# A change to a kernel

A Trainium2 kernel in raw Bass. Each change is traced through the code before it is run; then its result is given, and at the end why.

## The inputs

From the reference program:

~~~python
kernel_name = 'mk_conv_attn_hybrid_d2_conv_nhwc768_r4_fec9df'
~~~

The reference program's inputs, by name, type and shape:

~~~text
x: float32 [4, 16, 16, 192]
L0_conv_gate_w: float32 [8, 192]
L0_conv_fc1_w: float32 [8, 512, 192]
L0_conv_fc1_b: float32 [8, 512]
L0_conv_fc2_w: float32 [8, 192, 512]
L0_conv_fc2_b: float32 [8, 192]
L0_conv_w1_w: float32 [512, 192]
L0_conv_w1_b: float32 [512]
L0_conv_w3_w: float32 [512, 192]
L0_conv_w3_b: float32 [512]
L0_conv_w2_w: float32 [192, 512]
L0_conv_w2_b: float32 [192]
L1_attn_w_qkv: float32 [576, 192]
L1_attn_w_out: float32 [192, 192]
L1_attn_b_out: float32 [192]
L1_ffn_w_gate: float32 [192, 16]
L1_ffn_expert_bias: float32 [16]
L1_ffn_wg: float32 [16, 192, 384]
L1_ffn_wu: float32 [16, 192, 384]
L1_ffn_wd: float32 [16, 384, 192]
L1_ffn_swg: float32 [192, 384]
L1_ffn_swu: float32 [192, 384]
L1_ffn_swd: float32 [384, 192]
~~~

## The kernel

This version passes the check below. Parts that the changes do not touch are left out, as marked.

~~~python
from contextlib import ExitStack
import numpy as np
import concourse.bass as bass
from concourse import mybir
ALU = mybir.AluOpType
ACT = mybir.ActivationFunctionType
AXX = mybir.AxisListType.X
F32 = mybir.dt.float32
F32R = mybir.dt.float32r
I32 = mybir.dt.int32
U32 = mybir.dt.uint32
P = 128
IMAGES, TOKENS_IMG = 4, 256
T = IMAGES * TOKENS_IMG
NT = T // P
C = 192
CH = 96
NCH = C // CH
# ... lines 19 to 22 left out
HC = HEADS // HPC
QKC = 2 * HC
HALF = T // 2
TOPK = 2
E0, I0 = 8, 512
E1, I1 = 16, 384
NB0 = TOPK * T // P + E0 - 1
NB1 = TOPK * T // P + E1 - 1
EMPTY_ROW = 8192
C_IDENT = 0
# ... lines 33 to 42 left out
def constants():
# ... lines 44 to 53 left out
    c[:, C_BLK:C_BLK + NB1 + 1] = P * np.arange(NB1 + 1)[None, :]
    e = np.arange(E1)
    c[:E1, C_SUBT:C_SUBT + NT * E1] = np.tile(e[:, None] < e[None, :], (1, NT))
    c[:, C_SUM:C_SUM + HPC] = n[:, None] == n[None, 0:HPC] * HG + D
    c[:, C_LOW] = -1.0 * (n % HG >= D)
    return c
# ... lines 60 to 66 stand in the diff
        self.gap_exp = sem(f"L{n}_gap_exp")
        self.before_ready = sem(f"L{n}_before_ready")
# ... lines 69 to 73 left out
        self.expert_ready = sem(f"L{n}_expert_ready")
        self.in_blk_ready = sem(f"L{n}_in_blk_ready")
# ... lines 76 to 90 stand in the diff
        self.up_ps = sem(f"L{n}_up_ps")
        self.gate_act = sem(f"L{n}_gate_act")
        self.hid_ready = sem(f"L{n}_hid_ready")
        self.hid_t_ps = sem(f"L{n}_hid_t_ps")
        self.hid_t_ready = sem(f"L{n}_hid_t_ready")
        self.y_ps = sem(f"L{n}_y_ps")
# ... lines 97 to 103 stand in the diff
            return ctx.enter_context(nc.sbuf_tensor(name, shape, dt))
        def sem(name):
            return ctx.enter_context(nc.semaphore(name))
        bank = ctx.enter_context(nc.psum_tensor("bank", [P, 8, 512], F32))
        xn_rows = [nc.dram_tensor(f"xn_rows{l}", [T, C], F32).ap() for l in range(2)]
        y_rows = [nc.dram_tensor(f"y_rows{l}", [TOPK * T, C], F32).ap() for l in range(2)]
        def by_tile(ap):
            return ap.rearrange("(j p) c -> p j c", p=P)
        const = sb("const", [P, C_ALL])
        ident = const[:, C_IDENT:C_IDENT + P]
# ... lines 114 to 121 left out
        ones = sb("ones", [P, P])
        with nc.sbuf_tensor("w_first", [P, E1 * NCH * 2 * I1], F32) as w_first:
# ... lines 124 to 160 left out
        def w_parts(k, c, m):
            o = NCH * QKC * P + k * C if c is None else (k * QKC + c) * P
            return w_high[:, o:o + m], w_low[:, o:o + m]
        w_second = sb("w_second", [P, E1 * (I1 // P) * C])
        fc2 = w_second[:, 0:E0 * (I0 // P) * C]
# ... lines 166 to 172 stand in the diff
            with nc.sbuf_tensor("xn_low", [P, NCH, T], F32R) as xn_low:
                pass
        at_place = sb("at_place", [P, TOPK * NT, P], F32R)
        in_blk = sb("in_blk", [P, TOPK * NT, NB1 + 1], F32R)
        eq_blk = sb("eq_blk", [P, TOPK * NT, NB1 + 1])
        TABLES = TOPK * NT * (P + 2 * (NB1 + 1))
        sb("behind_tables", [P, 4096 - TABLES])
        def scratch_at(o, *dims):
            n = int(np.prod(dims))
            ap = scratch[:, o:o + n]
            return ap.rearrange("p (a b) -> p a b", a=dims[0]) if len(dims) == 2 else ap.rearrange(
                "p (a b c) -> p a b c", a=dims[0], b=dims[1])
        x_tok = sb("x_tok", [P, NT, C])
# ... lines 186 to 197 left out
        tok_stats = sb("tok_stats", [P, NT, 6])
        tok_mv = sb("tok_mv", [P, NT, 2])
# ... lines 200 to 206 stand in the diff
        top8 = sb("top8", [P, NT, 8])
        top8i = sb("top8i", [P, NT, 8], U32)
        choice = sb("choice", [P, NT, TOPK])
        gap = sb("gap", [P, NT])
        gap_e = sb("gap_e", [P, NT])
# ... lines 212 to 219 stand in the diff
        count_i = sb("count_i", [E1, 1], I32)
        count_i2 = sb("count_i2", [E1, 1], I32)
# ... lines 222 to 228 stand in the diff
        slot_j = sb("slot_j", [P, 2, TOPK * NT], I32)
        slot_f = sb("slot_f", [P, 2, TOPK * NT])
        empty = sb("empty", [P, NB1 + 1])
        slot_row = sb("slot_row", [P, NB1 + 1], I32)
        slot_tok = sb("slot_tok", [P, NB1 + 1], I32)
        rows = [sb(f"rows{i}", [P, C]) for i in range(2)]
# ... lines 235 to 237 left out
        hid_t = sb("hid_t", [P, I0])
# ... lines 239 to 241 left out
        def y_back_at(ap, tiles):
# ... lines 243 to 250 stand in the diff
        o_inv = sb("o_inv", [P, 2, HPC])
        o_inv_wide = act_h[:, 0:2 * P].rearrange("p (a g d) -> p a g d", a=2, g=HPC)
        q_high = [act_h, hid_t]
        e1 = [scratch_at(1024 * i, 4, TOKENS_IMG) for i in range(3)]
        p2_t = [scratch_at(3072, 4, TOKENS_IMG),
                xn_t_room[:, 0, :].rearrange("p (a b) -> p a b", a=4),
                g_room[:].rearrange("p a (b c) -> p (a b) c", b=2)]
        s_const, s_gate0, s_sh0, s_fc1, s_fc2 = (sem(n) for n in (
# ... lines 259 to 262 left out
        s_qkvw, w_high_ready, w_low_ready, xn_low_ready = (
# ... lines 264 to 270 stand in the diff
        var_ready, std_ready = sem("var_ready"), sem("std_ready")
# ... lines 272 to 277 left out
        for l, (E, NB, I) in enumerate(((E0, NB0, I0), (E1, NB1, I1))):
            layers.append(Layer(l, E, NB, I, (hid0, hid1)[l], sem))
        L0, L1 = layers
# ... lines 281 to 290 left out
        def chained(eng, s):
            n = [0]
            def step(ins):
                n[0] += 1
                ins.then_inc(s, 1)
            def join():
                eng.wait_ge(s, n[0])
            def go(ins):
                step(ins)
                join()
# ... lines 301 to 310 left out
        SUMS_AT = TOKENS_IMG
# ... lines 312 to 331 stand in the diff
                sp.dma_start(x_t[:, k], d["x_t"][:, k]).then_inc(s_x[k], 16)
            sp.dma_start(const[:, 0:C_TRI], d["const"][:, 0:C_TRI]).then_inc(s_const, 16)
            sp.dma_start(gate_w[0][:], d["gate0"]).then_inc(s_gate0, 16)
            sp.dma_start(w13, d["w13"]).then_inc(s_w13, 16)
# ... lines 336 to 347 stand in the diff
            sp.dma_start(wqkv[:, NCH * QKC * P:], d["wv"].rearrange("p k c -> p (k c)")).then_inc(s_qkvw, 16)
            sp.dma_start(gate_w[1][0:CH], d["gate1"]).then_inc(s_gate1, 16)
# ... lines 350 to 370 stand in the diff
                sp.dma_start(wg_up[:, e], d["gate_up"][:, e]).then_inc(s_w1a, 16)
            sp.wait_ge(xn_tok_ready, 2 * NT)
# ... lines 373 to 382 stand in the diff
            pool.wait_ge(L.slots_ready, 1)
            pool.wait_ge(xn_stored, 16 * (L.l + 1))
            def gather(b):
                pool.indirect_dma_start(
                    rows[b % 2][:], None, xn_rows[L.l],
                    bass.IndirectOffsetOnAxis(slot_tok[:, b:b + 1].bitcast(U32), 0),
                    bounds_check=T - 1, oob_is_err=False).then_inc(L.rows_in[b % 2], 16)
            def scatter(b):
                pool.wait_ge(L.y_ready, b + 1)
                pool.indirect_dma_start(
                    y_rows[L.l], bass.IndirectOffsetOnAxis(slot_row[:, b:b + 1].bitcast(U32), 0), y[b % 2][:], None,
                    bounds_check=TOPK * T - 1, oob_is_err=False).then_inc(L.scattered[b % 2], 16)
# ... lines 395 to 399 left out
            for b in range(L.NB):
                scatter(b)
                if b + AHEAD <= L.NB:
                    pool.wait_ge(L.rows_t_ps, b + AHEAD - 1)
# ... lines 404 to 410 stand in the diff
            for n, (ap, v) in enumerate(fills):
# ... lines 412 to 417 stand in the diff
                if c:
                    pool.wait_ge(spread_ps, c)
                nc.gpsimd.tensor_copy(o_inv_wide.rearrange("p a g d -> p (a g) d"),
                                      bc(o_inv[:].rearrange("p a g -> p (a g)"), 2, [P, 2 * HPC, HG])
                                      ).then_inc(wide_ready, 1)
            pool_blocks(pool, L1)
        def tp_bank(which, n):
            return 6 + n % 2 if which == 0 else (1, 2, 6, 7)[n] if which == 1 else (1, 2, 0, 7)[n]
        def act_norm_transposes(act, which, pairs):
            for n in pairs:
                act.wait_ge(tp_ps, which * (NT // 2) + n + 1)
                src = bank[:, tp_bank(which, n), :]
                if which == 0:
                    ins = nc.scalar.copy(xn_tok[:, 2 * n:2 * n + 2, :],
                                         src[:, 0:2 * C].rearrange("p (j c) -> p j c", c=C))
                else:
                    ins = nc.scalar.copy((xn_high if which == 1 else xn_t)[0:CH, :, 2 * n * P:(2 * n + 2) * P],
                                         src[0:CH].rearrange("p (k t) -> p k t", k=NCH))
                ins.then_inc(tp_out, 1)
        def act_std(act, which, half):
            act.wait_ge(var_ready, 2 * which + half)
            tiles = tok_rstd[:, half * NT // 2:(half + 1) * NT // 2]
            nc.scalar.sqrt(tiles, tiles).then_inc(std_ready, 1)
        def act_shared(act, L, s):
            ic = s % L.IC
            act.wait_ge(L.sh_a_ps, s + 1)
            if s >= 2:
                act.wait_ge(L.sh_h_ready, s - 1)
# ... lines 446 to 451 left out
        def act_rows(act, L, b):
            act.wait_ge(L.rows_t_ps, b + 1)
            nc.scalar.copy(rows_t[0:CH], bank[0:CH, 0, 0:NCH * P].rearrange("p (k t) -> p k t", k=NCH)
                           ).then_inc(L.rows_t_ready, 1)
        def act_block(act, L, b):
# ... lines 457 to 459 left out
            else:
                if not isinstance(b, int) or b > 0:
# ... lines 462 to 468 stand in the diff
                act.wait_ge(s_qkvw, 32)
                nc.scalar.copy(w_high, wqkv).then_inc(w_high_ready, 1)
            with act.Fori(0, (L.NB - 1) // 2) as i:
# ... lines 472 to 476 left out
        def _(act):
            act.wait_ge(var_ready, 1)
            nc.scalar.sqrt(grp_rstd[:], grp_rstd[:]).then_inc(std_ready, 1)
            for s in range(2 * L0.IC):
                act_shared(act, L0, s)
                if s == 0:
                    act_norm_transposes(act, 0, range(NT // 2))
# ... lines 484 to 490 stand in the diff
            for n in range(2 * QKC):
                c, half = n % QKC, n // QKC
                if n == SECOND_HALF:
                    act_norm_transposes(act, 1, (2, 3))
# ... lines 495 to 534 left out
            act_norm_transposes(act, 2, (0, 1))
            act_std(act, 2, 1)
            act_shared(act, L1, 0)
            act_norm_transposes(act, 2, (2, 3))
            for s in range(1, 2 * L1.IC):
                act_shared(act, L1, s)
# ... lines 541 to 546 stand in the diff
            step, join, go = chained(dve, dve_c)
            for k in range(NCH):
                dve.wait_ge(s_x[k], 16)
                for img in range(IMAGES):
                    step(v.bn_stats(chan_stats[:, k * IMAGES + img, :],
# ... lines 552 to 559 left out
            v.tensor_tensor(chan_dev[:], chan_dev[:], chan_mv[:, :, 1], ALU.add).then_inc(dev_ready, 1)
# ... lines 561 to 565 left out
            for img in range(IMAGES):
                for k in range(NCH):
                    n = k * IMAGES + img
                    span = slice(img * TOKENS_IMG, (img + 1) * TOKENS_IMG)
                    v.tensor_scalar(xn_t[0:CH, k, span], x_t[:, k, span], grp_mean[:, n:n + 1],
                                    grp_rstd[:, n:n + 1], ALU.subtract, ALU.mult).then_inc(xn_t_ready, 1)
            def route(L, stage):
                E, NBP = L.E, L.NB + 1
                if stage == "top2":
# ... lines 575 to 593 left out
                    for n, back in enumerate((1, 2, 4)):
                        dst = scan[:, n + 1, SCAN_PAD:, 0:E] if n < 2 else before[:, 1:, 0:E]
                        ins = v.tensor_tensor(dst, scan[:, n, SCAN_PAD:, 0:E],
                                              scan[:, n, SCAN_PAD - back:SCAN_PAD - back + NT, 0:E], ALU.add)
                        if n < 2:
                            go(ins)
                    ins.then_inc(L.before_ready, 1)
                elif stage == "weights":
                    dve.wait_ge(L.gap_exp, 1)
# ... lines 603 to 614 stand in the diff
                    go(v.tensor_scalar(count_i2[0:E], count_i[0:E], 7, 7, ALU.arith_shift_right,
                                       ALU.arith_shift_left))
                    go(v.tensor_copy(padded[0:E], count_i2[0:E]))
                    v.tensor_scalar(padded_b[0:E], ones[0:E, :], padded[0:E, 0:1], None, ALU.mult
                                    ).then_inc(L.pads_ready, 1)
                elif stage == "ended":
# ... lines 621 to 633 left out
                elif stage == "expert":
                    dve.wait_ge(L.expert_ps, 1)
                    for g, size in enumerate(L.sizes):
                        v.tensor_scalar(blk_weights[:, g, 0:NBP], bank[0:1, 3, 264:264 + NBP], float(E - 1),
                                        float(size), ALU.min, ALU.mult).then_inc(L.expert_ready, 1)
# ... lines 639 to 644 left out
                elif stage == "places":
                    n = TOPK * NT
                    v.tensor_tensor(at_place[:], bc(iota, 1, [P, n, P]), bc(slot_f[:, 0, :], 2, [P, n, P]),
                                    ALU.is_equal).then_inc(L.at_place_ready, 1)
                elif stage == "slots":
                    dve.wait_ge(L.slots_ps, 1)
                    row = bank[:, 6, 0:NBP]
                    go(v.tensor_scalar(empty[:, 0:NBP], row, 0.0, float(EMPTY_ROW + 1), ALU.is_equal, ALU.mult))
# ... lines 653 to 663 stand in the diff
                dve.wait_ge(L.sh_g_ready, s + 1)
                if L.l and half:
                    dve.wait_ge(xn_stored, 32)
                    dve.wait_ge(tp_ps, NT // 2 * 3)
                dst = L.hid[half][ic]
                if L.l == 0:
                    ins = v.scalar_tensor_tensor(dst, bank[:, 1 + s % 2, :], b13[:, 1, ic:ic + 1],
                                                 g_sh[s % 2][:], ALU.add, ALU.mult)
# ... lines 672 to 697 stand in the diff
                    q = slice(q * qkv_size // 4, (q + 1) * qkv_size // 4)
# ... lines 699 to 703 left out
            def product(L, b):
                dve.wait_ge(L.up_ps, b + 1)
                dve.wait_ge(L.gate_act, b + 1)
                v.tensor_tensor(act_h[:, 0:I1], bank[:, 6, 0:I1], act_g[:], ALU.mult).then_inc(L.hid_ready, 1)
            def result(L, b, u, turn):
# ... lines 709 to 727 stand in the diff
                        b = i * 2 + (u + 3)
                        hid_copy(L, b - 1)
                        if L.l:
                            product(L, b)
                        result(L, b - 1, u, i + 1)
                hid_copy(L, L.NB - 1)
                result(L, L.NB - 1, (L.NB - 1) % 2, (L.NB - 1) // 2)
            def ln_stats(half):
                tiles = range(half * NT // 2, (half + 1) * NT // 2)
                for j in tiles:
                    step(v.bn_stats(tok_stats[:, j, :], x_tok[:, j, :]))
                join()
                for j in tiles:
                    step(v.bn_aggr(tok_mv[:, j, :], tok_stats[:, j, :]))
                join()
                t = slice(tiles[0], tiles[-1] + 1)
                v.tensor_scalar(tok_rstd[:, t], tok_mv[:, t, 1], 1e-5, None, ALU.add).then_inc(var_ready, 1)
            def ln_rows(which, half):
                tiles = range(half * NT // 2, (half + 1) * NT // 2)
                t = slice(tiles[0], tiles[-1] + 1)
                dve.wait_ge(std_ready, 2 * which + half)
                go(v.reciprocal(tok_rstd[:, t], tok_rstd[:, t]))
                for j in tiles:
                    v.tensor_scalar(xn_tok[:, j, :], x_tok[:, j, :], tok_mv[:, j, 0:1], tok_rstd[:, j:j + 1],
                                    ALU.subtract, ALU.mult).then_inc(xn_tok_ready, 1)
            def stage(L, s):
                if isinstance(s, int):
                    shared(L, s)
                else:
                    route(L, s)
# ... lines 758 to 777 stand in the diff
                    xn_low_parts((2, 3))
                span = slice(half * HALF, (half + 1) * HALF)
                dve.wait_ge(high_ready, n + 1)
                if c < HC:
                    ins = v.scalar_tensor_tensor(q_parts[:, c, span], q_high[n % 2][:], minus_low,
                                                 bank[:, n % 6, :], ALU.mult, ALU.add)
# ... lines 784 to 841 left out
            ln_rows(2, 0)
            out_norm(N_CHUNKS - 1)
            residual(IMAGES - 1)
            ln_stats(1)
# ... lines 846 to 858 stand in the diff
                return slice(j * P, (j + 1) * P)
            def route(L, stage):
                E, NBP = L.E, L.NB + 1
                if stage == "count":
                    pe.wait_ge(L.before_ready, 1)
                    pe.matmul(bank[0:E, 3, 256:257], before[:, NT, 0:E], ones[:, 0:1],
                              start=True, stop=True).then_inc(L.count_ps, 1)
                elif stage == "rank":
                    pe.wait_ge(L.pads_ready, 1)
                    pe.wait_ge(s_tables, 16)
                    pe.wait_ge(tp_out, NT // 2)
                    dst = bank[:, 7, 0:NT * E].rearrange("p (j e) -> p j e", e=E)
                    subt = const[0:E, C_SUBT:C_SUBT + NT * E1].rearrange("p (j e) -> p j e", e=E1)[:, :, 0:E]
                    pe.matmul(dst, tri, scan[:, 0, SCAN_PAD:, 0:E], start=True, stop=False)
                    pe.matmul(dst, ones[:], before[:, 0:NT, 0:E], start=False, stop=False)
                    pe.matmul(dst, padded_b[0:E, :], subt, start=False, stop=True)
                    pe.matmul(bank[0:E, 3, 260:261], subt[:, 0, :], padded[0:E, :], start=True, stop=False)
                    pe.matmul(bank[0:E, 3, 260:261], ident[0:E, 0:E], padded[0:E, :], start=False, stop=True
                              ).then_inc(L.rank_ps, 1)
                elif stage == "expert":
                    pe.wait_ge(L.ended_ready, 1)
                    pe.matmul(bank[0:1, 3, 264:264 + NBP], ones[0:E, 0:1], ended[0:E, 0:NBP],
                              start=True, stop=True).then_inc(L.expert_ps, 1)
                elif stage == "slots":
                    n = TOPK * NT
                    pe.wait_ge(L.in_blk_ready, 1)
                    pe.wait_ge(L.at_place_ready, 1)
                    dst = bank[:, 6, 0:NBP]
                    for m in range(n):
# ... lines 888 to 900 stand in the diff
                    kr = rows_k if k == 1 else CH
# ... lines 902 to 905 left out
            def shared(L, s, g):
                half, ic = s // L.IC, s % L.IC
                w = w13 if L.l == 0 else sh1
                bk, done = ((4, L.sh_a_ps), (1, L.sh_c_ps))[g]
                if s >= 2:
                    pe.wait_ge(L.sh_g_ready if g == 0 else L.sh_h_ready, s - 1)
                for k in range(NCH):
                    ins = pe.matmul(bank[:, bk + s % 2, :], w[:, k, g, ic * P:(ic + 1) * P],
                                    xn_t[0:CH, k, half * HALF:(half + 1) * HALF],
                                    start=(k == 0), stop=(k == NCH - 1))
                ins.then_inc(done, 1)
            def out_tile(L, j):
                w = w2 if L.l == 0 else sh1d[:]
                half = j // (NT // 2)
# ... lines 920 to 938 stand in the diff
                    ins = pe.transpose(bank[0:CH, 0, tile(k)], rows[u][:, k * CH:(k + 1) * CH], ident)
                ins.then_inc(L.rows_t_ps, 1)
            def weights(L, b, g):
                tensor, size = (w_first, w_second)[g], L.sizes[g]
                start = pe.value_load(blk_weights[0:1, g, bass.ds(b, 1)], min_val=0, max_val=(L.E - 1) * size)
                def part(rows, o, n):
                    return tensor[0:rows, o:o + (L.E - 1) * size + n][:, bass.ds(start, n)]
                return part
            def first(L, b, w):
                pe.wait_ge(L.rows_t_ready, b + 1)
                if L.l == 0:
                    for k in range(NCH):
                        kr = CH + k
                        ins = pe.matmul(bank[:, 5, :], rows_t[0:kr, k, :], w(kr, k * I0, I0),
                                        start=(k == 0), stop=(k == NCH - 1))
                    ins.then_inc(L.first_ps, 1)
                else:
                    for g, done in enumerate((L.first_ps, L.up_ps)):
                        for k in range(NCH):
                            ins = pe.matmul(bank[:, 5 + g, 0:I1], rows_t[0:CH, k, :], w(CH, (k * 2 + g) * I1, I1),
                                            start=(k == 0), stop=(k == NCH - 1))
                        ins.then_inc(done, 1)
# ... lines 961 to 965 left out
            def second(L, b, w, first_block=False):
                pe.wait_ge(L.hid_t_ready, b + 1)
                if not first_block:
                    pe.wait_ge(L.y_ready, b)
                for ic in range(L.IC):
                    ins = pe.matmul(bank[:, 1, 0:C], hid_t[:, tile(ic)],
                                    w(P, ic * C, C),
# ... lines 973 to 982 stand in the diff
                    pe.wait_ge(s_fc1, 32)
                    pe.wait_ge(s_fc2, 16)
# ... lines 985 to 991 stand in the diff
                rows_transpose(L, 2, 0, 1)
                second(L, 0, weights(L, 0, 1), True)
                hid_transpose(L, 1)
                first(L, 2, weights(L, 2, 0))
                rows_transpose(L, 3, 1, 1)
                second(L, 1, weights(L, 1, 1))
                with pe.Fori(0, (L.NB - 3) // 2) as i:
                    w1 = weights(L, i * 2 + 3, 0)
                    for u in range(2):
                        b = i * 2 + (u + 3)
                        hid_transpose(L, b - 1)
                        first(L, b, w1)
                        w2 = weights(L, b - 1, 1)
                        rows_transpose(L, b + 1, u, i + 2)
                        if u == 0:
                            w1 = weights(L, b + 1, 0)
                        second(L, b - 1, w2)
                hid_transpose(L, L.NB - 1)
                second(L, L.NB - 1, weights(L, L.NB - 1, 1))
# ... lines 1011 to 1018 left out
            def stage(L, s):
                if isinstance(s, tuple):
                    if L.l == 0 and s == (0, 0):
                        pe.wait_ge(s_w13, 32)
# ... lines 1023 to 1028 stand in the diff
                        if j % 2 == 0:
                            pe.wait_ge(xn_t_ready, NCH * (j // 2 + 1))
                        logits(L, j)
                elif s == "rows":
                    for n in range(NT // 2):
                        if n >= 2:
                            pe.wait_ge(tp_out, n - 1)
                        for m in range(2):
                            for k in range(NCH):
                                ins = pe.transpose(bank[:, tp_bank(0, n), (m * NCH + k) * CH:(m * NCH + k + 1) * CH],
                                                   xn_t[0:CH, k, tile(2 * n + m)], ident[0:CH, 0:CH])
                        ins.then_inc(tp_ps, 1)
                else:
                    route(L, s)
# ... lines 1043 to 1050 stand in the diff
                    for k in range(NCH):
                        for m in range(2):
# ... lines 1053 to 1065 stand in the diff
                for k in range(NCH):
                    w, x = w_parts(k, c, P), [a[0:CH, k, half * HALF:(half + 1) * HALF] for a in (xn_high, xn_low)]
# ... lines 1068 to 1085 left out
            pe.wait_ge(parts_ready, 2 * QKC)
# ... lines 1087 to 1173 left out
            for j in range(NT // 2):
                logits(L1, j)
            pe.wait_ge(x_new, IMAGES)
            norm_transposes(2, 1)
            shared(L1, 1, 0)
            pe.wait_ge(tp_out, NT // 2 * 3)
            for j in range(NT // 2, NT):
# ... lines 1181 to 1191 stand in the diff
    from concourse.bass_utils import run_bass_kernel_spmd
    a = {k: np.asarray(v) for k, v in inputs.items()}
    def chunks(w):
        return w.reshape(NCH, CH, -1).transpose(1, 0, 2)
    x = a["x"].reshape(T, C)
    qkv = a["L1_attn_w_qkv"].reshape(3, HEADS, D, C)
# ... lines 1198 to 1201 left out
    arrays = {
        "x": x,
        "x_t": chunks(x.T),
        "const": constants(),
        "gate0": chunks(a["L0_conv_gate_w"].T),
# ... lines 1207 to 1214 stand in the diff
        .reshape(P, -1),
        "wqk": chunks(qk.reshape(-1, C).T).reshape(CH, NCH, QKC, P),
        "wv": chunks(a["L1_attn_w_qkv"][2 * C:].T),
        "wo": wo.reshape(HC, P, C).transpose(1, 0, 2),
        "gate1": chunks(a["L1_ffn_w_gate"]),
        "bias1": a["L1_ffn_expert_bias"].reshape(1, E1),
# ... lines 1221 to 1234 left out
~~~

## The check

Each version is built for the chip and then run in the instruction-level simulator with its race detector on. The run must end, and the outputs must be finite and agree with the reference within bounds. A version can fail by a data race, a semaphore race, a deadlock, NaN or inf, wrong values, a read of memory that it has not written, or a refusal by the build. The simulator fills memory that was never written with NaN and refuses most reads of bytes that still belong to an earlier tile.

## Change 1, to the kernel above

~~~diff
--- before.py
+++ after.py
@@ -60,7 +60,7 @@
 class Layer:
     def __init__(self, n, experts, blocks, inner, hid, sem):
         self.l, self.E, self.NB, self.I, self.IC, self.hid = n, experts, blocks, inner, inner // P, hid
-        self.sizes = (NCH * (n + 1) * inner, self.IC * C)
+        self.sizes = (NCH * (n + 1) * inner, self.IC * C) + (() if n else (C,))
         self.rows_in = [sem(f"L{n}_rows_in{i}") for i in range(2)]
         self.logits_ps = sem(f"L{n}_logits_ps")
         self.gap_ready = sem(f"L{n}_gap_ready")
@@ -76,15 +76,10 @@
         self.at_place_ready = sem(f"L{n}_at_place_ready")
         self.slots_ps = sem(f"L{n}_slots_ps")
         self.slots_ready = sem(f"L{n}_slots_ready")
-        self.comb_ready = sem(f"L{n}_comb_ready")
-        self.comb_ps = sem(f"L{n}_comb_ps")
-        self.comb_out = sem(f"L{n}_comb_out")
         self.sh_a_ps = sem(f"L{n}_sh_a_ps")
         self.sh_c_ps = sem(f"L{n}_sh_c_ps")
         self.sh_g_ready = sem(f"L{n}_sh_g_ready")
         self.sh_h_ready = sem(f"L{n}_sh_h_ready")
-        self.sh_y_ps = sem(f"L{n}_sh_y_ps")
-        self.sh_y_ready = sem(f"L{n}_sh_y_ready")
         self.rows_t_ps = sem(f"L{n}_rows_t_ps")
         self.rows_t_ready = sem(f"L{n}_rows_t_ready")
         self.first_ps = sem(f"L{n}_first_ps")
@@ -97,7 +92,9 @@
         self.y_ready = sem(f"L{n}_y_ready")
         self.scattered = [sem(f"L{n}_scattered{i}") for i in range(2)]
         self.y_in = [sem(f"L{n}_y_in{i}") for i in range(4)]
-        self.merged = sem(f"L{n}_merged")
+        self.diag_ready = sem(f"L{n}_diag_ready")
+        self.sum_ps = sem(f"L{n}_sum_ps")
+        self.sum_ready = sem(f"L{n}_sum_ready")
 def build(nc, d, out):
     with ExitStack() as ctx:
         def sb(name, shape, dt=F32):
@@ -166,7 +163,8 @@
         per_expert = NCH * 2 * I1
         EARLY = a // per_expert
         MIDDLE = (a + 3 * HC * T) // per_expert
-        comb_t = w_second[0:E0 + 1, E0 * (I0 // P) * C:E0 * (I0 // P) * C + T]
+        fc2_b = w_second[:, E0 * (I0 // P) * C:(E0 * (I0 // P) + E0) * C]
+        w2_b = w_second[:, (E0 * (I0 // P) + E0) * C:(E0 * (I0 // P) + E0 + 1) * C]
         with nc.sbuf_tensor("scratch", [P, 4096], F32) as scratch:
             pass
         with nc.sbuf_tensor("xn_high", [P, NCH, T], F32R) as xn_high:
@@ -200,7 +198,6 @@
         tok_rstd = sb("tok_rstd", [P, NT])
         gate_w = [sb("gate0", [CH, NCH, E0]), sb("gate1", [CH + 1, NCH, E1])]
         b13 = sb("b13", [P, 2, I0 // P])
-        b2 = sb("b2", [E0 + 1, C])
         sh1 = sb("sh1", [CH, NCH, 2, I1])
         sh1d = sb("sh1d", [P, I1 // P, C])
         logit = sb("logit", [P, NT, E1])
@@ -212,8 +209,6 @@
         gap_1 = sb("gap_1", [P, NT])
         weight = sb("weight", [P, TOPK, NT])
         picked = sb("picked", [P, TOPK, NT, E1])
-        comb = sb("comb", [P, NT, E0 + 1])
-        comb_a = sb("comb_a", [P, NT, E0])
         SCAN_PAD = NT // 2
         scan = sb("scan", [P, 3, SCAN_PAD + NT, E1])
         before = sb("before", [P, NT + 1, E1])
@@ -222,7 +217,7 @@
         padded = sb("padded", [E1, 1])
         padded_b = sb("padded_b", [E1, P])
         ended = sb("ended", [E1, NB1 + 1])
-        blk_weights = sb("blk_weights", [1, 2, NB1 + 1], I32)
+        blk_weights = sb("blk_weights", [1, 3, NB1 + 1], I32)
         at_rank = sb("at_rank", [P, TOPK, NT, E1])
         slot = sb("slot", [P, TOPK, NT])
         slot_i = sb("slot_i", [P, TOPK * NT], I32)
@@ -243,8 +238,9 @@
             return ap.rearrange("p (k j c) -> p k j c", k=TOPK, j=tiles)
         y_back = [[y_back_at(w_first[:, o:o + TOPK * NT // 2 * C], NT // 2)
                    for o in (E0 * NCH * I0, E0 * NCH * I0 + NCH * 2 * I0 + (I0 // P) * (C + T))],
-                  [y_back_at(scratch[:, o:o + TOPK * NT // 4 * C], NT // 4)
+                  [y_back_at(w_first[:, o:o + TOPK * NT // 4 * C], NT // 4)
                    for o in range(0, TOPK * NT * C, TOPK * NT // 4 * C)]]
+        diag_w = scratch_at(0, TOPK * NT, P)
         neg_max = sb("neg_max", [P, 4, 4])
         exp_sum = sb("exp_sum", [P, 4, 4])
         exp_inv = sb("exp_inv", [P, 2, 4])
@@ -264,7 +260,7 @@
             sem("qkv_w_loaded"), sem("qkv_w_high_ready"), sem("qkv_w_low_ready"), sem("xn_low_ready"))
         s_w13, s_tables = sem("w13_loaded"), sem("tables_loaded")
         filled = sem("fills_done")
-        x_tok_in = sem("x_tok_loaded")
+        x_tok_in, s_fc2b, x_biased = sem("x_tok_loaded"), sem("fc2_bias_loaded"), sem("x_biased")
         act_c, dve_c, pool_c = sem("act_own"), sem("dve_own"), sem("pool_own")
         chan_ready, dev_ready = sem("chan_stats_ready"), sem("chan_dev_ready")
         gmean_ps, gvar_ps = sem("group_mean_in_psum"), sem("group_var_in_psum")
@@ -312,20 +308,27 @@
         PASSES = ((0, 0), (1, 0), (0, 1))
         plan = {
             0: (["logits", (0, 0), (0, 1), "rows", (1, 0), "count", (1, 1), "rank", (2, 0), "expert", (2, 1), (3, 0),
-                 (3, 1), "slots", (4, 0), (4, 1), (5, 0), (5, 1), "comb", (6, 0), (6, 1), (7, 0), (7, 1)],
-                ["top2", 0, "pads", 1, "ended", "expert", "blocks", "places", 2, "slots", 3, "weights", 4, "comb", 5, 6,
-                 7]),
+                 (3, 1), "slots", (4, 0), (4, 1), (5, 0), (5, 1), (6, 0), (6, 1), "first rows", (7, 0), (7, 1)],
+                ["top2", 0, "pads", 1, "ended", "expert", "blocks", "places", 2, "slots", 3, "weights", 4, "diag0", 5,
+                 "diag1", 6, 7]),
             1: ([(1, 1), (2, 0), "count", (2, 1), "rank", (3, 0), "expert", (3, 1), (4, 0), (4, 1), (5, 0), "slots",
-                 (5, 1)],
+                 (5, 1), "out0", "out1", "out2", "first rows"],
                 [0, "top2", 1, "pads", 2, "ended", "expert", "blocks", "places", 3, "slots", 4, 5, "weights"]),
         }
-        OUT_AHEAD = (0, 4)
-        def out_bank(j):
-            return 3 + j % 2
+        SUM_BANKS = ((0, 3, 4, 5, 6, 7, 3, 4), (2, 3, 4, 0, 5, 6, 7, 1))
+        def sum_at(L, j):
+            return bank[:, SUM_BANKS[L.l][j], 0:C]
         SECOND_HALF = 3
         def bc(ap, axis, shape):
             return ap.unsqueeze(axis).to_broadcast(shape)
         block = ctx.enter_context(nc.Block())
+        def bring_back(eng, L, k):
+            for i in range(2):
+                eng.wait_ge(L.scattered[i], 16 * ((L.NB + 1 - i) // 2))
+            parts = len(y_back[L.l])
+            for q in range(parts):
+                eng.dma_start(y_back[L.l][q][:, k], by_tile(y_rows[L.l])
+                              [:, k * NT + q * NT // parts:k * NT + (q + 1) * NT // parts]).then_inc(L.y_in[q], 16)
         @block.sync
         def _(sp):
             for k in range(NCH):
@@ -336,12 +339,12 @@
             sp.dma_start(b13[:], d["b13"]).then_inc(s_w13, 16)
             sp.dma_start(const[:, C_TRI:], d["const"][:, C_TRI:]).then_inc(s_tables, 16)
             sp.dma_start(w2, d["w2"]).then_inc(s_sh0, 16)
-            sp.dma_start(b2[0:E0, :], d["fc2_b"]).then_inc(s_sh0, 16)
-            sp.dma_start(b2[E0:E0 + 1, :], d["w2_b"]).then_inc(s_sh0, 16)
             sp.dma_start(x_tok[:], by_tile(d["x"])).then_inc(x_tok_in, 16)
+            sp.dma_start(w2_b, d["w2_b"]).then_inc(x_tok_in, 16)
             sp.dma_start(fc1[0:CH], d["fc1"]).then_inc(s_fc1, 16)
             sp.dma_start(fc1[CH:CH + 1, :, 1, :], d["fc1_b"]).then_inc(s_fc1, 16)
             sp.dma_start(fc2, d["fc2"]).then_inc(s_fc2, 16)
+            sp.dma_start(fc2_b, d["fc2_b"]).then_inc(s_fc2b, 16)
             sp.wait_ge(tp_out, NT // 2)
             sp.dma_start(by_tile(xn_rows[0]), xn_tok[:]).then_inc(xn_stored, 16)
             sp.dma_start(wqkv[:, 0:NCH * QKC * P], d["wqk"].rearrange("p k c m -> p (k c m)")).then_inc(s_qkvw, 16)
@@ -350,21 +353,11 @@
             sp.dma_start(gate_w[1][CH:CH + 1, 1, :], d["bias1"]).then_inc(s_gate1, 16)
             sp.dma_start(sh1[:], d["sh1"]).then_inc(s_sh1, 16)
             sp.dma_start(sh1d[:], d["sh1d"]).then_inc(s_sh1, 16)
-            def bring_back(L):
-                for i in range(2):
-                    sp.wait_ge(L.scattered[i], 16 * ((L.NB + 1 - i) // 2))
-                parts = len(y_back[L.l])
-                for q in range(parts):
-                    for k in range(TOPK):
-                        sp.dma_start(y_back[L.l][q][:, k], by_tile(y_rows[L.l])
-                                     [:, k * NT + q * NT // parts:k * NT + (q + 1) * NT // parts]
-                                     ).then_inc(L.y_in[q], 16)
-            bring_back(L0)
+            bring_back(sp, L0, 0)
             sp.wait_ge(L0.y_ps, NB0)
             sp.dma_start(wo, d["wo"]).then_inc(s_attw, 16)
             for e in range(EARLY):
                 sp.dma_start(wg_up[:, e], d["gate_up"][:, e]).then_inc(s_w1a, 16)
-            sp.wait_ge(L0.sh_y_ps, NT)
             sp.dma_start(w_second[:], d["down"]).then_inc(s_w1b, 16)
             sp.wait_ge(sc_ps, N_PAIRS)
             for e in range(EARLY, MIDDLE):
@@ -373,10 +366,10 @@
             sp.dma_start(by_tile(xn_rows[1]), xn_tok[:]).then_inc(xn_stored, 16)
             for e in range(MIDDLE, E1):
                 sp.dma_start(wg_up[:, e], d["gate_up"][:, e]).then_inc(s_w1a, 16)
-            bring_back(L1)
+            bring_back(sp, L1, 0)
             for q in range(4):
                 t = slice(q * NT // 4, (q + 1) * NT // 4)
-                sp.wait_ge(L1.merged, q + 1)
+                sp.wait_ge(L1.sum_ready, (q + 1) * NT // 4)
                 sp.dma_start(by_tile(out)[:, t], x_tok[:, t]).then_inc(out_done, 16)
             sp.wait_ge(out_done, 16 * 4)
         def pool_blocks(pool, L):
@@ -404,7 +397,7 @@
                     gather(b + AHEAD)
         @block.gpsimd
         def _(pool):
-            fills = [(ones[:], 1.0), (rows[0][:], 0.0), (rows[1][:], 0.0), (comb[:, :, E0:E0 + 1], 1.0),
+            fills = [(ones[:], 1.0), (rows[0][:], 0.0), (rows[1][:], 0.0),
                      (xn_t[CH:CH + 1, 1, :], 1.0), (rows_t[CH:CH + 1, 1, :], 1.0),
                      (v_tok[:, :, :, D:HG], 0.0), (v_tok[:, :, :, D:D + 1], 1.0),
                      (before[:, 0, :], 0.0), (scan[:], 0.0)]
@@ -412,6 +405,8 @@
                 nc.gpsimd.memset(ap, v).then_inc(pool_c, 1)
                 pool.wait_ge(pool_c, n + 1)
             pool.sem_inc(filled, 1)
+            pool.wait_ge(x_tok_in, 32)
+            nc.gpsimd.tensor_tensor(x_tok[:], x_tok[:], bc(w2_b, 1, [P, NT, C]), ALU.add).then_inc(x_biased, 1)
             pool_blocks(pool, L0)
             for c in range(N_CHUNKS):
                 pool.wait_ge(inv_ready, c + 1)
@@ -462,7 +457,8 @@
                     act.wait_ge(L.hid_ready, b)
                 nc.scalar.activation(act_g[:], bank[:, 5, 0:I1], ACT.Silu).then_inc(L.gate_act, 1)
         def act_blocks(act, L):
-            act_rows(act, L, 0)
+            if L.l:
+                act_rows(act, L, 0)
             act_block(act, L, 0)
             act_rows(act, L, 1)
             if L.l == 0:
@@ -484,7 +480,10 @@
                 if s == 3:
                     act.wait_ge(L0.gap_ready, 1)
                     nc.scalar.activation(gap_e[:], gap[:], ACT.Exp).then_inc(L0.gap_exp, 1)
+                if s == 6:
+                    act_rows(act, L0, 0)
             act_blocks(act, L0)
+            bring_back(act, L0, 1)
             act_std(act, 1, 0)
             act_std(act, 1, 1)
             act_norm_transposes(act, 1, (0, 1))
@@ -541,6 +540,7 @@
             act.wait_ge(L1.gap_ready, 1)
             nc.scalar.activation(gap_e[:], gap[:], ACT.Exp).then_inc(L1.gap_exp, 1)
             act_blocks(act, L1)
+            bring_back(act, L1, 1)
         @block.vector
         def _(dve):
             v = nc.vector
@@ -603,12 +603,12 @@
                     go(v.tensor_scalar(gap_1[:], gap_e[:], 1.0, None, ALU.add))
                     go(v.reciprocal(weight[:, 0, :], gap_1[:]))
                     go(v.tensor_tensor(weight[:, 1, :], gap_e[:], weight[:, 0, :], ALU.mult))
-                    if L.l == 0:
-                        w = [bc(weight[:, k, :], 2, [P, NT, E]) for k in range(TOPK)]
-                        go(v.tensor_tensor(comb_a[:], picked[:, 0, :, 0:E], w[0], ALU.mult))
-                        go(v.tensor_tensor(comb[:, :, 0:E], picked[:, 1, :, 0:E], w[1], ALU.mult))
-                        v.tensor_tensor(comb[:, :, 0:E], comb[:, :, 0:E], comb_a[:], ALU.add
-                                        ).then_inc(L.comb_ready, 1)
+                elif stage in ("diag0", "diag1"):
+                    k = int(stage[-1])
+                    dve.wait_ge(L.slots_ps, 1)
+                    for j in range(NT):
+                        v.tensor_scalar(diag_w[:, k * NT + j, :], ident, weight[:, k, j:j + 1], None, ALU.mult
+                                        ).then_inc(L.diag_ready, 1)
                 elif stage == "pads":
                     dve.wait_ge(L.count_ps, 1)
                     go(v.tensor_scalar(count_i[0:E], bank[0:E, 3, 256:257], float(P - 1), None, ALU.add))
@@ -653,11 +653,6 @@
                     go(v.scalar_tensor_tensor(slot_row[:, 0:NBP], row, -1.0, empty[:, 0:NBP], ALU.add, ALU.add))
                     v.tensor_scalar(slot_tok[:, 0:NBP], slot_row[:, 0:NBP], EMPTY_ROW | (T - 1), None,
                                     ALU.bitwise_and).then_inc(L.slots_ready, 1)
-                elif stage == "comb":
-                    for half in range(2):
-                        dve.wait_ge(L.comb_ps, half + 1)
-                        v.tensor_copy(comb_t[:, half * HALF:(half + 1) * HALF], bank[0:E0 + 1, 7 * half, :]
-                                      ).then_inc(L.comb_out, 1)
             def shared(L, s):
                 half, ic = s // L.IC, s % L.IC
                 dve.wait_ge(L.sh_c_ps, s + 1)
@@ -672,26 +667,11 @@
                 else:
                     ins = v.tensor_tensor(dst, bank[:, 1 + s % 2, :], g_sh[s % 2][:], ALU.mult)
                 ins.then_inc(L.sh_h_ready, 1)
-            def out_tile(L, j):
+            def add_tile(L, j):
+                dve.wait_ge(L.sum_ps, j + 1)
                 if L.l == 0 and j == 0:
-                    dve.wait_ge(x_tok_in, 16)
-                dve.wait_ge(L.sh_y_ps, j + 1)
-                v.tensor_tensor(x_tok[:, j, :], bank[:, out_bank(j), 0:C], x_tok[:, j, :], ALU.add
-                                ).then_inc(L.sh_y_ready, 1)
-            def merge(L, q):
-                dve.wait_ge(L.sh_y_ready, NT)
-                dve.wait_ge(L.y_in[q], 16 * TOPK)
-                tiles = NT // len(y_back[L.l])
-                for k in range(TOPK):
-                    for m in range(tiles):
-                        j = q * tiles + m
-                        ins = v.scalar_tensor_tensor(x_tok[:, j, :], y_back[L.l][q][:, k, m, :],
-                                                     weight[:, k, j:j + 1], x_tok[:, j, :], ALU.mult, ALU.add)
-                        if k < TOPK - 1 or m < tiles - 1:
-                            step(ins)
-                    if k < TOPK - 1:
-                        join()
-                ins.then_inc(L.merged, 1)
+                    dve.wait_ge(x_biased, 1)
+                v.tensor_tensor(x_tok[:, j, :], x_tok[:, j, :], sum_at(L, j), ALU.add).then_inc(L.sum_ready, 1)
             def w_low_parts():
                 dve.wait_ge(w_high_ready, 1)
                 for q in range(4):
@@ -709,19 +689,31 @@
                 dve.wait_ge(L.y_ps, b + 1)
                 if not isinstance(turn, int) or turn > 0:
                     dve.wait_ge(L.scattered[u], turn * 16)
-                v.tensor_copy(y[u][:], bank[:, 1, 0:C]).then_inc(L.y_ready, 1)
+                if L.l:
+                    ins = v.tensor_copy(y[u][:], bank[:, 1, 0:C])
+                else:
+                    at = dve.value_load(blk_weights[0:1, 2, bass.ds(b, 1)], min_val=0, max_val=(E0 - 1) * C)
+                    ins = v.tensor_tensor(y[u][:], bank[:, 1, 0:C], fc2_b[:, bass.ds(at, C)], ALU.add)
+                ins.then_inc(L.y_ready, 1)
             def blocks(L):
                 if L.l:
                     product(L, 0)
+                else:
+                    dve.wait_ge(s_fc2b, 16)
+                    dve.wait_ge(L.expert_ready, len(L.sizes))
                 hid_copy(L, 0)
                 if L.l:
                     product(L, 1)
                 result(L, 0, 0, 0)
+                if L.l:
+                    route(L, "diag0")
                 hid_copy(L, 1)
                 if L.l:
                     product(L, 2)
                 result(L, 1, 1, 0)
-                if L.l == 0:
+                if L.l:
+                    route(L, "diag1")
+                else:
                     w_low_parts()
                 with dve.Fori(0, (L.NB - 3) // 2) as i:
                     for u in range(2):
@@ -758,20 +750,24 @@
             for s in plan[0][1]:
                 stage(L0, s)
             blocks(L0)
-            for j in range(NT):
-                out_tile(L0, j)
-            for half in range(2):
-                merge(L0, half)
-                dve.wait_ge(L0.merged, half + 1)
-                ln_stats(half)
-                ln_rows(1, half)
+            for j in range(NT // 2):
+                add_tile(L0, j)
+            dve.wait_ge(L0.sum_ready, NT // 2)
+            ln_stats(0)
+            ln_rows(1, 0)
             def xn_low_parts(pairs):
                 for n in pairs:
                     dve.wait_ge(tp_out, NT // 2 + n + 1)
                     t = slice(2 * n * P, (2 * n + 2) * P)
                     v.tensor_tensor(xn_low[0:CH, :, t], bank[0:CH, tp_bank(1, n), :].rearrange("p (k t) -> p k t", k=NCH),
                                     xn_high[0:CH, :, t].bitcast(F32), ALU.subtract).then_inc(xn_low_ready, 1)
-            xn_low_parts((0, 1))
+            for j in range(NT // 2, NT):
+                add_tile(L0, j)
+                if j == NT - 2:
+                    xn_low_parts((0, 1))
+            dve.wait_ge(L0.sum_ready, NT)
+            ln_stats(1)
+            ln_rows(1, 1)
             for n in range(2 * QKC):
                 c, half = n % QKC, n // QKC
                 if n == SECOND_HALF:
@@ -846,13 +842,9 @@
             ln_rows(2, 1)
             for s in plan[1][1]:
                 stage(L1, s)
-            for j in range(OUT_AHEAD[1]):
-                out_tile(L1, j)
             blocks(L1)
-            for j in range(OUT_AHEAD[1], NT):
-                out_tile(L1, j)
-            for q in range(4):
-                merge(L1, q)
+            for j in range(NT):
+                add_tile(L1, j)
         @block.tensor
         def _(pe):
             def tile(j):
@@ -888,13 +880,6 @@
                         ins = pe.matmul(dst, at_place[:, m, :], in_blk[:, m, 0:NBP],
                                         start=(m == 0), stop=(m == n - 1))
                     ins.then_inc(L.slots_ps, 1)
-                elif stage == "comb":
-                    pe.wait_ge(L.comb_ready, 1)
-                    for half in range(2):
-                        for j in range(NT // 2):
-                            ins = pe.transpose(bank[0:E0 + 1, 7 * half, tile(j)],
-                                               comb[:, half * NT // 2 + j, :], ident)
-                        ins.then_inc(L.comb_ps, 1)
             def logits(L, j):
                 rows_k = CH + 1 if L.l else CH
                 for k in range(NCH):
@@ -920,19 +905,25 @@
                 pe.wait_ge(L.sh_h_ready, (half + 1) * L.IC)
                 if j == 0:
                     pe.wait_ge(L.sh_g_ready, 2 * L.IC)
-                    pe.wait_ge(L.expert_ready, 2)
+                    pe.wait_ge(L.sh_h_ready, 2 * L.IC)
+                    pe.wait_ge(L.expert_ready, len(L.sizes))
                     if L.l == 0:
-                        pe.wait_ge(L.comb_out, 2)
-                        pe.wait_ge(s_sh0, 48)
-                if j >= 2:
-                    pe.wait_ge(L.sh_y_ready, j - 1)
-                dst = bank[:, out_bank(j), 0:C]
-                if L.l == 0:
-                    pe.matmul(dst, comb_t[:, tile(j)], b2[:], start=True, stop=False)
+                        pe.wait_ge(s_sh0, 16)
+                if SUM_BANKS[L.l][j] == 0:
+                    pe.wait_ge(L.rows_t_ready, L.NB + 1)
+                if SUM_BANKS[L.l][j] == 1:
+                    pe.wait_ge(L.y_ready, L.NB)
                 for ic in range(L.IC):
-                    ins = pe.matmul(dst, L.hid[half][ic][:, tile(j % (NT // 2))], w[:, ic, :],
-                                    start=(L.l == 1 and ic == 0), stop=(ic == L.IC - 1))
-                ins.then_inc(L.sh_y_ps, 1)
+                    pe.matmul(sum_at(L, j), L.hid[half][ic][:, tile(j % (NT // 2))], w[:, ic, :],
+                              start=(ic == 0), stop=False)
+            def add_experts(L, j):
+                pe.wait_ge(L.diag_ready, TOPK * NT)
+                tiles = NT // len(y_back[L.l])
+                pe.wait_ge(L.y_in[j // tiles], 16 * TOPK)
+                for k in range(TOPK):
+                    ins = pe.matmul(sum_at(L, j), diag_w[:, k * NT + j, :], y_back[L.l][j // tiles][:, k, j % tiles, :],
+                                    start=False, stop=(k == TOPK - 1))
+                ins.then_inc(L.sum_ps, 1)
             def rows_transpose(L, b, u, n):
                 pe.wait_ge(L.rows_in[u], (n + 1) * 16)
                 for k in range(NCH):
@@ -973,10 +964,8 @@
                                     start=(ic == 0), stop=(ic == L.IC - 1))
                 ins.then_inc(L.y_ps, 1)
             def blocks(L):
-                pe.wait_ge(L.expert_ready, 2)
-                if L.l == 0:
-                    pe.wait_ge(L.comb_out, 2)
-                rows_transpose(L, 0, 0, 0)
+                pe.wait_ge(L.expert_ready, len(L.sizes))
+                w0 = weights(L, 0, 0)
                 pe.wait_ge(L.sh_g_ready, 2 * L.IC)
                 pe.wait_ge(L.sh_h_ready, 2 * L.IC)
                 if L.l == 0:
@@ -985,7 +974,7 @@
                 else:
                     pe.wait_ge(s_w1a, 16 * E1)
                     pe.wait_ge(s_w1b, 16)
-                first(L, 0, weights(L, 0, 0))
+                first(L, 0, w0)
                 rows_transpose(L, 1, 1, 0)
                 hid_transpose(L, 0)
                 first(L, 1, weights(L, 1, 0))
@@ -1023,6 +1012,10 @@
                     if L.l == 0 and s[0] in (0, L.IC):
                         pe.wait_ge(xn_t_ready, NCH * IMAGES // 2 * (s[0] // L.IC + 1))
                     shared(L, *s)
+                elif s == "first rows":
+                    rows_transpose(L, 0, 0, 0)
+                elif s in ("out0", "out1", "out2"):
+                    out_tile(L, int(s[-1]))
                 elif s == "logits":
                     pe.wait_ge(s_gate0, 16)
                     for j in range(NT):
@@ -1043,8 +1036,6 @@
             for s in plan[0][0]:
                 stage(L0, s)
             blocks(L0)
-            for j in range(NT):
-                out_tile(L0, j)
             def norm_transposes(which, half):
                 for n in (2 * half, 2 * half + 1):
                     pe.wait_ge(xn_tok_ready, (which - 1) * NT + 2 * (n + 1))
@@ -1053,13 +1044,25 @@
                             ins = pe.transpose(bank[0:CH, tp_bank(which, n), (k * 2 + m) * P:(k * 2 + m + 1) * P],
                                                xn_tok[:, 2 * n + m, k * CH:(k + 1) * CH], ident)
                     ins.then_inc(tp_ps, 1)
+            for j in range(6):
+                out_tile(L0, j)
+            for j in range(6):
+                add_experts(L0, j)
+            pe.wait_ge(L0.sum_ready, 2)
+            out_tile(L0, 6)
+            add_experts(L0, 6)
             norm_transposes(1, 0)
+            pe.wait_ge(L0.sum_ready, 3)
+            out_tile(L0, 7)
+            add_experts(L0, 7)
             pe.wait_ge(xn_low_ready, 2)
             pe.wait_ge(w_low_ready, 4)
             for n in range(2 * QKC):
                 c, half = n % QKC, n // QKC
                 if n == SECOND_HALF:
                     norm_transposes(1, 1)
+                    pe.wait_ge(L0.sum_ready, NT)
+                if n == QKC:
                     pe.wait_ge(xn_low_ready, 4)
                 if n >= 6:
                     pe.wait_ge(parts_ready, n - 5)
@@ -1181,11 +1184,11 @@
                 logits(L1, j)
             for s in plan[1][0]:
                 stage(L1, s)
-            for j in range(OUT_AHEAD[1]):
+            blocks(L1)
+            for j in range(3, NT):
                 out_tile(L1, j)
-            blocks(L1)
-            for j in range(OUT_AHEAD[1], NT):
-                out_tile(L1, j)
+            for j in range(NT):
+                add_experts(L1, j)
 _OUT = ((4, 16, 16, C), "float32")
 def kernel(**inputs):
     import concourse.bacc as bacc
@@ -1207,8 +1210,8 @@
         "w13": np.stack([chunks(a["L0_conv_w1_w"].T), chunks(a["L0_conv_w3_w"].T)], 2),
         "b13": np.stack([a["L0_conv_w1_b"].reshape(-1, P).T, a["L0_conv_w3_b"].reshape(-1, P).T], 1),
         "w2": a["L0_conv_w2_w"].T.reshape(I0 // P, P, C).transpose(1, 0, 2),
-        "fc2_b": a["L0_conv_fc2_b"],
-        "w2_b": a["L0_conv_w2_b"].reshape(1, C),
+        "fc2_b": np.broadcast_to(a["L0_conv_fc2_b"].reshape(1, -1), (P, E0 * C)),
+        "w2_b": np.broadcast_to(a["L0_conv_w2_b"].reshape(1, C), (P, C)),
         "fc1": a["L0_conv_fc1_w"].transpose(2, 0, 1).reshape(NCH, CH, E0, I0).transpose(1, 2, 0, 3),
         "fc1_b": a["L0_conv_fc1_b"].reshape(1, E0, I0),
         "fc2": a["L0_conv_fc2_w"].transpose(2, 0, 1).reshape(I0 // P, P, E0, C).transpose(1, 2, 0, 3)
~~~

### Trace

1. The diff, in order.
- `Layer`: `sizes` gains a third entry `(C,)` for layer 0. The comb, `sh_y` and `merged` semaphores go; `diag_ready`, `sum_ps`, `sum_ready` come.
- Buffers: `fc2_b` and `w2_b` sit in `w_second` behind `fc2`, replacing `comb_t`; `b2`, `comb`, `comb_a` go; `blk_weights` has 3 rows; layer 1's `y_back` moves to `w_first`; `diag_w` is the first 2048 elements of `scratch`.
- Semaphores `s_fc2b`, `x_biased`; new `plan`; `SUM_BANKS`; `bring_back` takes an engine and a `k`.
- sync: new bias loads, `bring_back` for `k` 0 only, no wait before the `down` load, output waits `sum_ready`.
- gpsimd: adds `w2_b` into `x_tok`.
- scalar: row copy of block 0 after `s == 6`; `bring_back(..., 1)` for both layers.
- vector: `diag0`/`diag1`, bias in `result`, `add_tile` for `out_tile` and `merge`; the layer 0 tail is reordered.
- tensor: "first rows", `out_tile` without a closing matmul, `add_experts`, reordered tail.
- host: biases broadcast to 128 rows.

2. Space and bounds. `fc2` is 8*4*192 = 6144 elements, `fc2_b` runs 6144..7680, `w2_b` 7680..7872, and `w_second` has 16*3*192 = 9216. The dynamic slice reaches at most 7*192+192 = 1536, the width of `fc2_b`. Host shapes (128, 1536) and (128, 192) match. Closed.

3. Does the `down` load overwrite biases still in use? The sync queue first passes `bring_back(sp, L0, 0)`, which waits `scattered[0]` >= 16*12 and `scattered[1]` >= 16*11. With NB0 = 16+7 = 23 that is every block, and each scatter waits `y_ready`, so all `result` reads of `fc2_b` are over. The gpsimd read of `w2_b` precedes those scatters on its queue; the DMAs that raise `scattered` are issued later. The GpSimd add uses SBUF operands only, legal by the Trainium skill's SBUF and GPSIMD pages. Nothing fails here on the printed lines.

4. Third block weight. `for g, size in enumerate(L.sizes)` increments `expert_ready` 3 times in layer 0; DVE and PE wait `len(L.sizes)`. `blk_weights` has row 2. Closed.

5. First rows. PE emits (6,0), (6,1), "first rows", (7,0). `rows_transpose(L0, 0, 0, 0)` waits `rows_in[0]` >= 16, which gpsimd raises after `slots_ready` and `xn_stored`. DVE does "slots" between shared 2 and 3, so it does not need (7,0). ACT's `act_rows(act, L0, 0)` after `s == 6` matches `rows_t_ps` >= 1, and the transpose writes bank 0 while shared uses 1, 2, 4, 5. Closed.

6. `diag_w`. `at_place` is placed where the earlier with-blocks of `scratch` and `xn_high` were released, so `diag_w` can lie over `at_place`. The write is guarded by `dve.wait_ge(L.slots_ps, 1)`, after the matmuls that read `at_place`. PE waits `diag_ready` >= 16, matching 2 stages of 8. `xn_high` has the same base: its first half covers elements 0..511 and 1024..1535, that is diagonals 0..3 and 8..11. Those serve j = 0..3, used by `add_experts` before `norm_transposes(1, 0)`. The second half comes after `add_experts(L0, 7)`. PE matmuls complete in program order by the Trainium skill's TensorE page, so this ordering holds.

7. Sum banks, layer 0: j = 0..7 use 0, 3, 4, 5, 6, 7, 3, 4. Bank 0 waits `rows_t_ready` >= 24, reached by transposes for b = 0..23. Reuse of bank 3 by j = 6 waits `sum_ready` 2; reuse of bank 4 by j = 7 waits 3. Each group starts with `start=(ic == 0)` and ends in `add_experts`; j = 0..5 sit in six separate banks. Closed.

8. `y_in`: two DMAs of 16 per part, one from sync and one from scalar, waited at `16 * TOPK` = 32, the full sum. Layer 1 `y_back` fills `w_first` 0..3072 (four parts of 768), after all scatters and so after every `first`. Closed.

9. The reordered vector tail against scalar. DVE now runs: `add_tile` 0..3, `ln_stats(0)`, `ln_rows(1, 0)`, `add_tile` 4, 5, 6, then at `if j == NT - 2:` `xn_low_parts((0, 1))`, then `add_tile` 7, `ln_stats(1)`, `ln_rows(1, 1)`. Can scalar serve the middle call?

`xn_low_parts` begins with `dve.wait_ge(tp_out, NT // 2 + n + 1)`: with NT = 8 and n = 0 that is `tp_out` >= 5. The "rows" copies give 4 increments (`act_norm_transposes(act, 0, range(NT // 2))`). The fifth must come from `act_norm_transposes(act, 1, (0, 1))`.

Scalar's printed lines after its blocks are `bring_back(act, L0, 1)`, `act_std(act, 1, 0)`, `act_std(act, 1, 1)`, `act_norm_transposes(act, 1, (0, 1))`, contiguous in the hunk.

`act_std` waits `var_ready` >= 2*which + half. For (1, 0) it is 2; for (1, 1) it is 3.

10. Values of `var_ready`. Scalar's first line waits 1, the group variance; `ln_stats(0)` makes 2; `ln_stats(1)` makes 3. The matching `std_ready` waits in `ln_rows`, 2 for (1, 0) and 3 for (1, 1), agree: one group square root plus one per half. So `act_std(act, 1, 1)` can pass only after DVE issues `ln_stats(1)`.

In the old order both `ln_stats` calls preceded `xn_low_parts((0, 1))`, so two `act_std` calls in a row were harmless. In the new order DVE stops at `tp_out` >= 5 with `var_ready` = 2, and scalar stops at `var_ready` >= 3 with `tp_out` = 4. Each is in-order, so neither reaches the increment the other needs.

11. Can another engine break it? PE does `norm_transposes(1, 0)` on `xn_tok_ready` from `ln_rows(1, 0)`, raising `tp_ps` but not `tp_out`. It then needs `sum_ready` 3, already there, finishes tile 7, and blocks at `pe.wait_ge(xn_low_ready, 2)`. No printed line outside scalar raises `tp_out`. The cycle is independent of timing.

12. Rest, briefly. Layer 1's "out0".."out2" use banks 2, 3, 4, with bank 2 last written by shared and covered by the `sh_h_ready` wait; banks 0 and 1 have their own waits. Output waits `sum_ready` 2, 4, 6, 8. None is reached, as the stop lies in layer 0's tail.

13. Weighing. The memory accesses before the tail close by the waits quoted, with the unsynchronised `w2_b` release on sync the only loose one and only possible. The DVE/scalar cycle of steps 9 and 10 is certain on every schedule. The forecast is that the run stops for ever after DVE's seventh layer 0 tile sum.

Verdict before the run: it deadlocks (chance of passing: 3 in 100).

### Result

The version failed with a data race.

~~~text
RaceCondition: Single-core race (core 0)
WRITE(w_second) without proper synchronization with prior op READ(w_second) which is Pool instruction #15, but this WRITE is only synchronized with Pool instructions through #13. The current op is SDMA packets on HWDGE queue of SP (qSPDynamicHW) engines 0,1,2,3,4,5,6,7,8,9,10,11,12,13,14,15 (#28 on engine 0).
Prior Instruction I-137 :  PL TensorTensor wait:S[x_tok_loaded]>=32 out=[dt.float32@x_tok_set:[[1536, 128], [1, 1536]]] in=[dt.float32@x_tok_set:[[1536, 128], [1, 1536]], dt.float32@w_second_set+7680:[[9216, 128], [0, 8], [1, 192]]] op=AluOpType.add  update:S[x_biased]++1
Current Instruction I-84 :  SP DMACopy out=[dt.float32@w_second_set:[[9216, 128], [1, 9216]]] in=[dt.float32@in_down_set:[[9216, 128], [1, 9216]]] queue=qSPDynamicHW mode=Copy oob_is_err=True cce_op=AluOpType.bypass single_packet=False ant_dge_precooked=True  update:S[down_loaded]+=16
~~~

## Trying a fix

The message pairs Pool instruction #15, the add that reads `w_second` from element 7680 (`w2_b`) and raises `x_biased`, with SP's `down` load over all 9216 elements; SP is ordered only behind Pool #13. Step 3 argued from queue order: Pool issues the scatters after the add, but their completions on `scattered` do not show that the compute instruction before them has finished. The change placed `w2_b` there and left only DVE waiting on `x_biased`. A repair must order the load after that read, so SP waits on `x_biased` directly before it; the `fc2_b` reads are already covered through `y_ready` and `scattered`. Steps 9 and 10 hold a second fault: ACT waits for `var_ready` 3 before raising `tp_out` to 5, which DVE needs first. Its transposes must precede `act_std(act, 1, 1)`.

~~~diff
--- before.py
+++ after.py
@@ -359,4 +359,5 @@
             for e in range(EARLY):
                 sp.dma_start(wg_up[:, e], d["gate_up"][:, e]).then_inc(s_w1a, 16)
+            sp.wait_ge(x_biased, 1)
             sp.dma_start(w_second[:], d["down"]).then_inc(s_w1b, 16)
             sp.wait_ge(sc_ps, N_PAIRS)
@@ -486,6 +487,6 @@
             bring_back(act, L0, 1)
             act_std(act, 1, 0)
+            act_norm_transposes(act, 1, (0, 1))
             act_std(act, 1, 1)
-            act_norm_transposes(act, 1, (0, 1))
             for n in range(2 * QKC):
                 c, half = n % QKC, n // QKC
~~~

`x_biased` is raised once, by the add itself, so the wait covers its read and needs nothing that SP supplies later. With the two ACT lines exchanged, `tp_out` reaches 6 on `var_ready` 2, DVE passes to tile 7 and `ln_stats(1)`, and `std_ready` still reaches 3. No count or space changes. The remaining risk is a fault hidden behind the first: `diag_w` or a held sum bank may meet a buffer or transpose placed in left-out lines. A pass is more likely than not. Chance of passing: 72 in 100.

The patched version passed the check.

The run confirms that the two hunks together pass; neither was run alone, and nothing was run on a chip. The patch cures both faults, giving up only the freedom of the `down` load to start before Pool's add ends. "Its transposes must precede `act_std(act, 1, 1)`" is too strong: moving `xn_low_parts((0, 1))` behind `ln_stats(1)` on DVE would also break the cycle.

## Why change 1 failed

The deciding rule agrees with the Trainium skill's GPSIMD page: an instruction's completion gates whatever waits on its semaphore and does not hold back the next Pool instruction.

In the passing kernel `comb_t` lay behind `fc2`, and `sp.wait_ge(L0.sh_y_ps, NT)` kept the load behind its readers. For the cycle, the rule is that two in-order engines must not each wait for an increment that the other issues later. Harm on a chip from the race is unclear: no semaphore enforces the order, yet 23 blocks of work lie between.

The trace in hindsight. Step 3 went wrong. It wrote that the add "precedes those scatters on its queue" and closed with "Nothing fails here", taking queue order for completion. Searching the printed waits for `x_biased` would have found one, on DVE, and none on sync's path to the `down` load. Step 13 then called the release "loose" and "only possible", contradicting that close, and ranked it below the cycle.

Sync reaches the load without needing DVE's tail, so the race could be reported before the stall.

The cycle of steps 9 to 11 holds in the code, but no run showed it: the race ended the first run, and the patched version removes both faults at once.

To carry over. When a change gives a reused buffer a new reader on another engine and drops the wait that covered the old reader, look before the overwriting DMA for a wait that is ordered after the new reader's completion, most simply one on a semaphore the new reader itself raises. The completion of later DMAs issued from the same Pool queue does not stand in for it, unless Pool has waited for that reader's completion, or drained behind it, before it issues them.
